# Causal masking of the first score pass (s1) and its row maximum, with the constants they use

A Trainium2 kernel in raw Bass, reviewed for correctness before it was run.

## The reference

~~~python
import numpy as np
import jax
import jax.numpy as jnp
def _softmax(x, axis=-1):
    return jax.nn.softmax(x, axis=axis)
def _gelu(x):
    return jax.nn.gelu(x, approximate=True)
def _silu(x):
    return jax.nn.silu(x)
def _sigmoid(x):
    return jax.nn.sigmoid(x)
def _layernorm(x, axis=-1, eps=1e-05):
    m = jnp.mean(x, axis=axis, keepdims=True)
    v = jnp.var(x, axis=axis, keepdims=True)
    return (x - m) / jnp.sqrt(v + eps)
def _scatter_add(tgt, idx, src, axis=0):
    return tgt.at[idx].add(src)
def _segment_sum(src, seg, n):
    return jax.ops.segment_sum(src, seg, n)
kernel_name = 'mk_adaln_d1_jaxref_r8_37b329'
def setup_inputs(seed: int=0):
    np.random.seed(seed)
    _w = jnp.asarray
    def _L0_attn_setup():
        import jax, jax.numpy as jnp
        import numpy as np
        import math
        H = 16
        N_EMBD = 128
        EPS = 1e-05
        key = jax.random.key(seed)
        ks = jax.random.split(key, 6)
        B, T, C = (2, 256, 128)
        x = jax.random.normal(ks[0], (B, T, C), dtype=jnp.float32)
        s = 0.02
        Wq = jax.random.normal(ks[1], (C, N_EMBD), dtype=jnp.float32) * s
        Wk = jax.random.normal(ks[2], (C, N_EMBD), dtype=jnp.float32) * s
        Wv = jax.random.normal(ks[3], (C, N_EMBD), dtype=jnp.float32) * s
        Wo = jax.random.normal(ks[4], (N_EMBD, C), dtype=jnp.float32) * s
        return {'x': x, 'Wq': Wq, 'bq': jnp.zeros((N_EMBD,), jnp.float32), 'Wk': Wk, 'bk': jnp.zeros((N_EMBD,), jnp.float32), 'Wv': Wv, 'bv': jnp.zeros((N_EMBD,), jnp.float32), 'Wo': Wo, 'bo': jnp.zeros((C,), jnp.float32), 'gamma': jnp.ones((C,), jnp.float32), 'beta': jnp.zeros((C,), jnp.float32)}
    _L0_attn_in = _L0_attn_setup()
    def _L0_ffn_setup():
        import jax, jax.numpy as jnp
        import numpy as np
        TOP_K = 2
        NUM_EXPERTS = 8
        key = jax.random.key(seed)
        ks = jax.random.split(key, 8)
        h, d, ds, E = (128, 64, 128, NUM_EXPERTS)
        s = 1.0 / np.sqrt(h)
        return {'x': jax.random.normal(ks[0], (2, 256, h), jnp.float32), 'router': jax.random.normal(ks[1], (h, E), jnp.float32) * s, 'experts_gate': jax.random.normal(ks[2], (E, h, d), jnp.float32) * s, 'experts_up': jax.random.normal(ks[3], (E, h, d), jnp.float32) * s, 'experts_down': jax.random.normal(ks[4], (E, d, h), jnp.float32) * (1.0 / np.sqrt(d)), 'shared_gate': jax.random.normal(ks[5], (h, ds), jnp.float32) * s, 'shared_up': jax.random.normal(ks[6], (h, ds), jnp.float32) * s, 'shared_down': jax.random.normal(ks[7], (ds, h), jnp.float32) * (1.0 / np.sqrt(ds))}
    _L0_ffn_in = _L0_ffn_setup()
    _L0_c = _w((lambda *s: np.random.randn(*s).astype(np.float32) * 0.05)(8, 128))
    _L0_wmod = _w((lambda *s: np.random.randn(*s).astype(np.float32) * 0.05)(128, 6 * 128) * 128 ** (-0.5))
    _d = {'L0_attn_x': _L0_attn_in['x'], 'L0_attn_Wq': _L0_attn_in['Wq'], 'L0_attn_bq': _L0_attn_in['bq'], 'L0_attn_Wk': _L0_attn_in['Wk'], 'L0_attn_bk': _L0_attn_in['bk'], 'L0_attn_Wv': _L0_attn_in['Wv'], 'L0_attn_bv': _L0_attn_in['bv'], 'L0_attn_Wo': _L0_attn_in['Wo'], 'L0_attn_bo': _L0_attn_in['bo'], 'L0_attn_gamma': _L0_attn_in['gamma'], 'L0_attn_beta': _L0_attn_in['beta'], 'L0_ffn_router': _L0_ffn_in['router'], 'L0_ffn_experts_gate': _L0_ffn_in['experts_gate'], 'L0_ffn_experts_up': _L0_ffn_in['experts_up'], 'L0_ffn_experts_down': _L0_ffn_in['experts_down'], 'L0_ffn_shared_gate': _L0_ffn_in['shared_gate'], 'L0_ffn_shared_up': _L0_ffn_in['shared_up'], 'L0_ffn_shared_down': _L0_ffn_in['shared_down'], 'L0_c': _L0_c, 'L0_wmod': _L0_wmod}
    _x0 = _d['L0_attn_x']
    _d['L0_attn_x'] = jax.random.normal(jax.random.fold_in(jax.random.key(seed), 1), (8, 512, 128), dtype=_x0.dtype)
    del _x0
    return _d
def reference(L0_attn_x, L0_attn_Wq, L0_attn_bq, L0_attn_Wk, L0_attn_bk, L0_attn_Wv, L0_attn_bv, L0_attn_Wo, L0_attn_bo, L0_attn_gamma, L0_attn_beta, L0_ffn_router, L0_ffn_experts_gate, L0_ffn_experts_up, L0_ffn_experts_down, L0_ffn_shared_gate, L0_ffn_shared_up, L0_ffn_shared_down, L0_c, L0_wmod):
    def _L0_attn_ref(x, Wq, bq, Wk, bk, Wv, bv, Wo, bo, gamma, beta):
        import jax, jax.numpy as jnp
        import numpy as np
        import math
        H = 16
        N_EMBD = 128
        EPS = 1e-05
        B, T, _ = x.shape
        Dh = N_EMBD // H
        def split_heads(y):
            return y.reshape(B, T, H, Dh).transpose(0, 2, 1, 3)
        q = split_heads(x @ Wq + bq)
        k = split_heads(x @ Wk + bk)
        v = split_heads(x @ Wv + bv)
        att = jnp.einsum('bhtd,bhsd->bhts', q, k) * (1.0 / math.sqrt(Dh))
        causal = jnp.tril(jnp.ones((T, T), dtype=bool))
        att = jnp.where(causal[None, None], att, -jnp.inf)
        att = jax.nn.softmax(att, axis=-1)
        o = jnp.einsum('bhts,bhsd->bhtd', att, v)
        o = o.transpose(0, 2, 1, 3).reshape(B, T, N_EMBD)
        y = o @ Wo + bo
        mu = jnp.mean(y, axis=-1, keepdims=True)
        var = jnp.var(y, axis=-1, keepdims=True)
        return (y - mu) * jax.lax.rsqrt(var + EPS) * gamma + beta
    def _L0_ffn_ref(x, router, experts_gate, experts_up, experts_down, shared_gate, shared_up, shared_down):
        import jax, jax.numpy as jnp
        import numpy as np
        TOP_K = 2
        NUM_EXPERTS = 8
        b, s, h = x.shape
        E = router.shape[1]
        shared_act = jax.nn.silu(jnp.einsum('bsh,hd->bsd', x, shared_gate))
        shared_up_out = jnp.einsum('bsh,hd->bsd', x, shared_up)
        shared_out = jnp.einsum('bsd,dh->bsh', shared_act * shared_up_out, shared_down)
        router_probs = jax.nn.softmax(jnp.einsum('bsh,he->bse', x, router), axis=-1)
        topk_probs, topk_idx = jax.lax.top_k(router_probs, TOP_K)
        coef = jnp.sum(jax.nn.one_hot(topk_idx, E, dtype=x.dtype) * topk_probs[..., None], axis=2)
        coef = coef.reshape(b * s, E)
        x_flat = x.reshape(b * s, h)
        gate = jnp.einsum('th,ehd->etd', x_flat, experts_gate)
        up = jnp.einsum('th,ehd->etd', x_flat, experts_up)
        expert_out = jnp.einsum('etd,edh->eth', jax.nn.silu(gate) * up, experts_down)
        routed = jnp.einsum('eth,te->th', expert_out, coef)
        return routed.reshape(b, s, h) + shared_out
    x = L0_attn_x
    mod = (_silu(L0_c) @ L0_wmod).reshape(L0_c.shape[0], 6, 1, -1)
    sa, ca, ga, sb, cb, gb = (mod[:, 0], mod[:, 1], mod[:, 2], mod[:, 3], mod[:, 4], mod[:, 5])
    ga = (2 * (ga >= 0) - 1) * jnp.maximum(jnp.abs(ga), 0.25)
    gb = (2 * (gb >= 0) - 1) * jnp.maximum(jnp.abs(gb), 0.25)
    h = _layernorm(x, axis=-1) * (1 + ca) + sa
    x = x + ga * _L0_attn_ref(h, L0_attn_Wq, L0_attn_bq, L0_attn_Wk, L0_attn_bk, L0_attn_Wv, L0_attn_bv, L0_attn_Wo, L0_attn_bo, L0_attn_gamma, L0_attn_beta)
    h = _layernorm(x, axis=-1) * (1 + cb) + sb
    x = x + gb * _L0_ffn_ref(h, L0_ffn_router, L0_ffn_experts_gate, L0_ffn_experts_up, L0_ffn_experts_down, L0_ffn_shared_gate, L0_ffn_shared_up, L0_ffn_shared_down)
    return x
_drawn_inputs = setup_inputs
def setup_inputs(seed=0):
    import zlib
    import numpy as np
    out = dict(_drawn_inputs(seed))
    spreads = {'L0_attn_bq': (0.0, 0.8),
     'L0_attn_bk': (0.0, 0.8),
     'L0_attn_bv': (0.0, 0.1),
     'L0_attn_bo': (0.0, 0.1),
     'L0_attn_gamma': (1.0, 0.2),
     'L0_attn_beta': (0.0, 0.359)}
    factors = {'L0_attn_Wq': 8.0, 'L0_attn_Wk': 8.0, 'L0_attn_Wv': 3.871}
    for name, (base, spread) in spreads.items():
        noise = np.random.default_rng([zlib.crc32(name.encode()), seed]).standard_normal(out[name].shape)
        drawn = base * np.exp(spread * noise) if base else spread * noise
        out[name] = jnp.asarray(drawn.astype(out[name].dtype))
    for name, factor in factors.items():
        out[name] = (out[name] * factor).astype(out[name].dtype)
    return out
~~~

## The kernel before

This version passed the check below.

Parts that the change does not touch are left out, as marked.

~~~python
from contextlib import ExitStack
import numpy as np
import concourse.bass as bass
from concourse import mybir
F32 = mybir.dt.float32
BF16 = mybir.dt.bfloat16
ALU = mybir.AluOpType
ACT = mybir.ActivationFunctionType
AX_X = mybir.AxisListType.X
P = 128
B = 8
T = 512
TT = T // P
C = 128
H = 16
DH = C // H
GH = 4
G = H // GH
PARTS = 3
KROWS = PARTS * PARTS * DH
MROWS = KROWS + PARTS
SROWS = PARTS * DH
E = 8
DE = 64
FB = E * DE // P
MB = FB + 1
VC = 32
EPS = 1e-5
SCALE = DH ** -0.5
NEXT_UP = 1.1 * 2.0 ** -24
MASKED = -3.0e38
# ... lines 32 to 36 left out
P_AT = {0: 0, 3: 512, 1: 640, 2: 1024}
P_LEN = 1280
PV_ORDER = [(0, 1), (1, 2), (3, 2), (2, 3)]
SELECT_AFTER = (3, 7, 9)
SELECTS = len(SELECT_AFTER)
EXTRA = {
# ... lines 43 to 61 left out
LAST = ["y", "ystat", "yn", "x2", "x2stat", "x2n", "x2t", "lg", "route", "prob", "above", "rank",
        "g0", "u0", "g1", "g2", "u1", "g3", "ct", "u2", "c0", "g4", "c1", "u3", "u4", "c2", "c3",
        "down0", "down1", "down2", "down3", "down4", "fin"]
PV_STEPS = [13, 1, 2, 2]
STEPS = 15
S1_STEPS = [0, 0, 2, 2, 3, 5, 5, 7, 8, 9, 10]
S2_STEPS = [4, 6, 6, 8, 8, 9, 10, 10, 12, 13]
LATER = {
# ... lines 70 to 111 left out
PROLOGUE = [(0, *numbered(name)) for name in (
    "xin", "xs", "cond", "xn", "late", "xt", "gates0", "q", "gates1", "k", "gates2", "stack", "v", "gates3")]
KINDS = {-1: PROLOGUE, 0: slots(False, True, True), **{b: slots(True, True, True) for b in range(1, B - 1)},
         B - 1: slots(True, True, False), B: slots(True, False, False)}
LOOP = (1, B - 1)
MISC_TASKS = ("o", "ot", "y", "x2t", "lg", "ct", "c", "xt", "q", "k", "v", "max")
# ... lines 118 to 153 left out
def block_kernel(nc, x, Wq, bq, Wk, bk, Wv, bv, Wo, bo, gamma, beta, router, w_gate, w_up, w_down,
                 sh_gate, sh_up, sh_down, cond, wmod, out):
    q_scr = nc.dram_tensor("q_scr", [P, PARTS, T], BF16, kind="Internal").ap()
    k_scr = [nc.dram_tensor(f"k_scr{r}", [P, PARTS, T], BF16, kind="Internal").ap()
             for r in range(PARTS)]
    with ExitStack() as ctx:
        def sb(name, shape, dt=F32):
            return ctx.enter_context(nc.sbuf_tensor(name, shape, dt))
        def bank(name):
            return ctx.enter_context(nc.psum_tensor(name, [P, 512], F32))
        def sem(name):
            return ctx.enter_context(nc.semaphore(name))
        s1_bank = [bank("s1_bank0"), bank("s1_bank1")]
        s2_bank = [bank("s2_bank0"), bank("s2_bank1")]
        pv_bank, misc, gate_bank, up_bank = (bank(x) for x in ("pv_bank", "misc", "gate_bank", "up_bank"))
        misc_tok = misc[:, :].rearrange("p (t c) -> p t c", t=TT)
        misc_bf = misc[:, :].bitcast(BF16)
        wq, wk, wv, wo = (sb(x, [P, C]) for x in ("wq", "wk", "wv", "wo"))
        wg, wu = sb("wg", [P, MB * P]), sb("wu", [P, MB * P])
        wd = sb("wd", [P, MB, C])
        w_router = sb("w_router", [P, P])
        bq_col, bk_col = sb("bq_col", [P, 1]), sb("bk_col", [P, 1])
        bv_col, bv_rep = sb("bv_col", [P, 1]), sb("bv_rep", [P, P])
        wo_sum, wo_mean, bo_sum, bo_mean = (sb(x, [P, 1]) for x in ("wo_sum", "wo_mean", "bo_sum", "bo_mean"))
        bo_row, gamma_row, beta_row = (sb(x, [P, C]) for x in ("bo_row", "gamma_row", "beta_row"))
        wmod_sb = sb("wmod_sb", [P, 6 * C])
        cond_sb, cond_t, cond_s = (sb(x, [B, P]) for x in ("cond_sb", "cond_t", "cond_s"))
        cond_T = sb("cond_T", [P, B])
        cond_rep = sb("cond_rep", [P, B, P])
        mod_cols = sb("mod_cols", [P, 4, B])
        gate_a, gate_b = sb("gate_a", [P, B, C]), sb("gate_b", [P, B, C])
        gate_sign, gate_abs = sb("gate_sign", [P, B, C]), sb("gate_abs", [P, B, C])
        gamma_a, beta_a = sb("gamma_a", [P, B, C]), sb("beta_a", [P, B, C])
        ident, ident_bf = sb("ident", [P, P]), sb("ident_bf", [P, P], BF16)
        causal = sb("causal", [P, P], BF16)
        pick = sb("pick", [P, FB, 2, DE], BF16)
        neg_half = sb("neg_half", [P, TT])
        zero_row = sb("zero_row", [1, 512], BF16)
        x_in, x_n = sb("x_in", [P, TT, C]), sb("x_n", [P, TT, C])
        h1T = sb("h1T", [P, T])
        q_parts, k_parts = sb("q_parts", [P, PARTS, T], BF16), sb("k_parts", [P, PARTS, T], BF16)
        q_rest, k_rest = sb("q_rest", [P, T]), sb("k_rest", [P, T])
        q_stack, k_stack = sb("q_stack", [P, H, T], BF16), sb("k_stack", [P, H, T], BF16)
        v_aug = [sb(f"v_aug{i}", [P, TT, H, VC]) for i in range(2)]
        row_max = [sb(f"row_max{i}", [P, PARTS, GH, TT]) for i in range(2)]
        max_rows = sb("max_rows", [PARTS * GH * TT, P], BF16)
        probs = [sb(f"probs{i}", [P, GH, P_LEN]) for i in range(2)]
        u_sb = sb("u_sb", [P, T])
        denom = sb("denom", [P, TT * GH])
        o_tok = sb("o_tok", [P, TT, C])
        oT = sb("oT", [P, T])
        x_res, y_sb, x2, x2_n = (sb(x, [P, TT, C]) for x in ("x_res", "y_sb", "x2", "x2_n"))
        h2T = sb("h2T", [P, T])
        stats = {k: sb(f"stats_{k}", [P, TT, 6]) for k in ("x", "x2")}
        mean_var = {k: sb(f"mean_var_{k}", [P, TT, 2]) for k in ("x", "x2")}
        var_eps = {k: sb(f"var_eps_{k}", [P, TT]) for k in ("x", "y", "x2")}
        rstd = {k: sb(f"rstd_{k}", [P, TT]) for k in ("x", "y", "x2")}
        y_sq, square = sb("y_sq", [P, TT]), sb("square", [P, TT, C])
        wd_b = sb("wd_b", [P, MB, C])
        lmax, esum, erec = (sb(x, [P, TT]) for x in ("lmax", "esum", "erec"))
        logit, expo, rank, coef, coef_rest = (
            sb(x, [P, TT, E]) for x in ("logit", "expo", "rank", "coef", "coef_rest"))
# ... lines 216 to 260 left out
        QKV_DMAS, ROW_DMAS, FFN_DMAS = 5, 4, 11
        Q_DMAS = 2 * PARTS
        SCR_DMAS = 1 + 1 + 2 * (PARTS - 1)
        GATE_USES = MB + 1
        ROUTE_STEPS = 6
# ... lines 266 to 284 left out
        def _(sp):
# ... lines 286 to 288 left out
            for dst, src in ((wq, Wq), (wk, Wk), (wv, Wv)):
                sp.dma_start(dst[:, :], src).then_inc(qkv_in, 16)
            sp.dma_start(bq_col[:, :], bq.unsqueeze(1)).then_inc(qkv_in, 16)
            sp.dma_start(bk_col[:, :], bk.unsqueeze(1)).then_inc(qkv_in, 16)
            def load_stacks(it, g, written=scr_written):
                need(sp, s2_written, it * (G * U2) + U2 * (g + 1 - G))
# ... lines 295 to 301 left out
            def run(it, s, name, a):
# ... lines 303 to 318 left out
                        if done is first_written:
                            sp.wait_ge(minus_ones, 1)
                            load_stacks(0, 0, first_written)
                    if isinstance(it, int) and it < 0:
                        load_stacks(0, 1)
                if name == "load" and s < 2:
                    load_stacks(it, s + 2)
                if name == "load" and s >= 2 and has_next(it):
                    load_stacks(it + 1, s - 2)
                if name == "max":
                    sp.wait_ge(misc_read, misc_at(it, (s, "max", 0)) + 1)
                    sp.dma_start(q_stack[KROWS:MROWS, GH * s:GH * s + GH, :].rearrange("p h (b t) -> p (h b) t", t=P),
                                 max_rows[:, :]).then_inc(max_landed, 16)
                if name == "fin":
                    sp.wait_ge(gate_read, it * GATE_USES)
                    sp.dma_start(tok(out, it - 1), out_sb[:, :, :]).then_inc(stored, 16)
            def has_next(it):
                return not isinstance(it, int) or it < B - 1
            walk(sp, "sp", run)
            sp.wait_ge(stored, 16 * B)
        @block.gpsimd
        def _(pool):
            nc.gpsimd.memset(ident[:, :], 0.0)
            nc.gpsimd.memset(neg_half[:, :], -0.5)
            nc.gpsimd.memset(zero_row[:, :], 0.0)
            nc.gpsimd.memset(ident_bf[:, :], 0.0)
            nc.gpsimd.memset(w_router[:, :], 0.0)
            nc.gpsimd.memset(causal[:, :], 0.0).then_inc(const_step, 1)
            pool.wait_ge(const_step, 1)
            for m in (ident, ident_bf):
                final = nc.gpsimd.affine_select(out=m[:, :], in_=m[:, :], compare_op=ALU.not_equal, fill=1.0,
                                               base=0, pattern=[[-1, P]], channel_multiplier=1)
            final = nc.gpsimd.affine_select(out=causal[:, :], in_=causal[:, :], compare_op=ALU.is_ge, fill=MASKED,
                                           base=0, pattern=[[-1, P]], channel_multiplier=1)
            final.then_inc(const_done, 1)
            def late_constants():
                nc.gpsimd.memset(pick[:, :, :, :], 0.0)
                nc.gpsimd.memset(coef_parts[:, :, :], 0.0)
                for va in v_aug:
                    final = nc.gpsimd.memset(va[:, :, :, :], 0.0)
                final.then_inc(const_step, 1)
                pool.wait_ge(const_step, 2)
                for va in v_aug:
                    final = nc.gpsimd.memset(va[:, :, :, DH:DH + 1], 1.0)
                final.then_inc(const_step, 1)
                for part in range(PARTS):
                    pool.wait_ge(const_step, 3 + part)
                    nc.gpsimd.affine_select(out=pick[:, :, :, :], in_=pick[:, :, :, :], compare_op=ALU.not_equal,
                                            fill=1.0, base=-part * E, pattern=[[-2, FB], [-1, 2], [0, DE]],
                                            channel_multiplier=1).then_inc(const_step, 1)
                pool.wait_ge(const_step, 3 + PARTS)
            def inv_std(key, mv_sem, ve_sem, rstd_sem, b1):
                need_all(pool, (const_done, 1), (mv_sem, b1))
                nc.gpsimd.tensor_scalar(var_eps[key][:, :], mean_var[key][:, :, 1], EPS, None, ALU.add).then_inc(ve_sem, 1)
                pool.wait_ge(ve_sem, b1)
                nc.gpsimd.tensor_tensor(rstd[key][:, :], var_eps[key][:, :], neg_half[:, :], ALU.pow).then_inc(rstd_sem, 1)
            def split_rest(it, name, parts, rest, second, done):
                need_all(pool, (const_done, 1), (misc_read, misc_at(it, name) + 1), (scr_written, it * (16 * SCR_DMAS) + 16 * SCR_DMAS))
                nc.gpsimd.tensor_scalar(parts[:, 1, :], rest[:, :], 1.0, None, ALU.mult).then_inc(second, 1)
                pool.wait_ge(second, it + 2)
                nc.gpsimd.tensor_tensor(parts[:, 2, :], rest[:, :], parts[:, 1, :], ALU.subtract).then_inc(done, 1)
            def run(it, s, name, a):
                if name == "xs":
                    inv_std("x", x_mv, x_ve, x_rstd, it + 2)
                if name == "xn" and not first(it):
                    need_all(pool, (const_done, 1), (x_rstd, it + 2))
                    for t in range(TT):
                        final = nc.gpsimd.tensor_scalar(x_n[:, t, :], x_in[:, t, :], mean_var["x"][:, t, 0:1],
                                                       rstd["x"][:, t:t + 1], ALU.subtract, ALU.mult)
                    final.then_inc(x_norm, 1)
# ... lines 389 to 398 left out
                if name == "c" and not last(it):
                    pool.wait_ge(misc_read, misc_at(it, (s, "c", a)) + 1)
                    pool.wait_ge(up_read, it * MB + (a + 1 - MB))
                    nc.gpsimd.tensor_tensor(hidden[:, a, :], hidden[:, a, :], coef_sb[:, :], ALU.mult).then_inc(weighted, 1)
                if name == "q" and not first(it):
                    split_rest(it, (s, "q", 0), q_parts, q_rest, q_second, q_split)
# ... lines 405 to 417 left out
                if name == "ystat":
                    need_all(pool, (const_done, 1), (y_squares, it))
                    nc.gpsimd.tensor_scalar(var_eps["y"][:, :], y_sq[:, :], 1.0 / C, EPS, ALU.mult, ALU.add).then_inc(y_ve, 1)
                    pool.wait_ge(y_ve, it)
                    nc.gpsimd.tensor_tensor(rstd["y"][:, :], var_eps["y"][:, :], neg_half[:, :], ALU.pow).then_inc(y_rstd, 1)
                if name == "x2stat":
                    inv_std("x2", x2_mv, x2_ve, x2_rstd, it)
                if name == "ot":
                    pool.wait_ge(xres_in, it * 16)
                    pool.wait_ge(vec_setup, 1)
                    nc.gpsimd.tensor_tensor(x_res[:, :, :], x_res[:, :, :], over_tiles(beta_a[:, it - 1, :]),
                                            ALU.add).then_inc(xres_ready, 1)
                if name == "rank":
                    c = coef[:, :, :]
                    cp = [coef_parts[:, :, E * k:E * k + E] for k in range(PARTS)]
                    need_all(pool, (const_done, 1), (coef_ready, it))
                    nc.gpsimd.tensor_scalar(cp[0], c, 1.0, None, ALU.mult).then_inc(coef_step, 1)
                    pool.wait_ge(coef_step, it * 3 - 2)
                    nc.gpsimd.tensor_tensor(coef_rest[:, :, :], c, cp[0], ALU.subtract).then_inc(coef_step, 1)
                    need_all(pool, (const_done, 1), (coef_step, it * 3 - 1))
                    nc.gpsimd.tensor_scalar(cp[1], coef_rest[:, :, :], 1.0, None, ALU.mult).then_inc(coef_step, 1)
                    pool.wait_ge(coef_step, it * 3)
                    nc.gpsimd.tensor_tensor(cp[2], coef_rest[:, :, :], cp[1], ALU.subtract).then_inc(coef_split, 1)
            walk(pool, "pool", run)
        @block.scalar
        def _(act):
            act.wait_ge(cond_in, 32)
            nc.scalar.activation(cond_t[:, :], cond_sb[:, :], ACT.Tanh, scale=0.5).then_inc(ct_step, 1)
            act.dma_start(bv_col[:, :], bv.unsqueeze(1)).then_inc(rows_in, 16)
            for dst, src in ((gamma_row, gamma), (beta_row, beta), (bo_row, bo)):
                act.dma_start(dst[:, :], src.unsqueeze(0).to_broadcast([P, C])).then_inc(rows_in, 16)
            act.dma_start(wo[:, :], Wo).then_inc(ffn_in, 16)
            act.wait_ge(const_done, 1)
            act.dma_start(w_router[:, 0:E], router).then_inc(ffn_in, 16)
            for dst, experts, shared in ((wg, w_gate, sh_gate), (wu, w_up, sh_up)):
                act.dma_start(dst[:, 0:FB * P].rearrange("p (e d) -> p e d", e=E),
                              experts.rearrange("e h d -> h e d")).then_inc(ffn_in, 16)
                act.dma_start(dst[:, FB * P:MB * P], shared).then_inc(ffn_in, 16)
            for m in range(FB):
                act.dma_start(wd[:, m, :], w_down[2 * m:2 * m + 2].rearrange("e d h -> (e d) h")).then_inc(ffn_in, 16)
# ... lines 458 to 464 left out
            def run(it, s, name, a):
# ... lines 466 to 468 left out
                if name == "xt":
                    act.wait_ge(misc_written, misc_at(it, (s, "xt", 0)) + 1)
                    nc.scalar.activation(h1T[:, :], misc[:, :], ACT.Identity, scale=mod_cols[:, 1, it + 1].unsqueeze(1),
                                         bias=mod_cols[:, 0, it + 1].unsqueeze(1)).then_inc(misc_read, 1)
                if name == "q":
                    part_first(it, (s, "q", 0), bq_col, q_parts, q_first)
                if name == "k":
                    part_first(it, (s, "k", 0), bk_col, k_parts, k_first)
                if name == "v":
                    act.wait_ge(misc_written, misc_at(it, (s, "v", 0)) + 1)
                    need(act, pv_done, it * G)
                    if first(it):
                        act.wait_ge(const_step, 3)
                    nc.scalar.activation(v_aug[(it + 1) % 2][:, :, :, 0:DH],
                                         misc[:, :].rearrange("p (t h d) -> p t h d", t=TT, h=H),
                                         ACT.Copy).then_inc(misc_read, 1)
                if name == "s2":
# ... lines 486 to 493 left out
                    else:
                        dst = pr[:, h:h + 2, P_AT[2]:P_AT[2] + 256]
                        src = src.rearrange("p (a b) -> p a b", a=2)
                    nc.scalar.activation(dst, src, ACT.Exp, scale=SCALE).then_inc(exp_done, 1)
                if name == "uev":
                    act.wait_ge(pv_done, it * G + (s - 1))
# ... lines 500 to 513 left out
                if name == "x2t":
                    act.wait_ge(misc_written, misc_at(it, (s, "x2t", 0)) + 1)
                    nc.scalar.activation(h2T[:, :], misc[:, :], ACT.Identity, scale=mod_cols[:, 3, it - 1].unsqueeze(1),
                                         bias=mod_cols[:, 2, it - 1].unsqueeze(1)).then_inc(misc_read, 1)
                if name == "ystat":
                    act.wait_ge(misc_read, misc_at(it, (s_of(it, "y"), "y", 0)) + 1)
# ... lines 520 to 532 left out
                if name == "g":
                    act.wait_ge(gate_written, it * MB + (a + 1 - MB))
                    if a > 0:
                        act.wait_ge(gate_read, it * GATE_USES + (a - GATE_USES))
                    nc.scalar.activation(tanh_sb[:, :], gate_of(it, a)[:, :], ACT.Tanh, scale=0.5).then_inc(tanh_ready, 1)
            walk(act, "act", run)
        @block.vector
        def _(dve):
            nc.vector.memset(k_stack[64:MROWS, :, :].rearrange("p h t -> p (h t)").bitcast(F32),
                             float(np.array([0xBF80BF80], np.uint32).view(np.float32)[0])).then_inc(minus_ones, 1)
            def condition():
# ... lines 544 to 550 left out
                nc.vector.tensor_scalar(mod_cols[:, 1::2, :], up_bank[:, 2 * B:4 * B].rearrange("p (j b) -> p j b", j=2),
                                        1.0, None, ALU.add).then_inc(ct_step, 1)
                dve.wait_ge(ct_step, 5)
                nc.vector.tensor_copy(cond_rep[:, :, :], cond_T[:, :].unsqueeze(2).to_broadcast([P, B, P])).then_inc(ct_step, 1)
            def gates(i):
                dve.wait_ge(cond_mm, 3 + i)
# ... lines 557 to 560 left out
            def modulation(i):
# ... lines 562 to 566 left out
                if i in (0, 2):
                    nc.vector.tensor_scalar(gate_sign[:, :, :], gate[:, :, :], 0.0, 2.0, ALU.is_ge, ALU.mult).then_inc(ct_step, 1)
                    dve.wait_ge(ct_step, at + 1)
                    nc.vector.tensor_scalar(gate_sign[:, :, :], gate_sign[:, :, :], -1.0, None, ALU.add).then_inc(ct_step, 1)
                if i in (1, 3):
                    nc.vector.tensor_tensor(gate_abs[:, :, :], gate[:, :, :], gate_sign[:, :, :], ALU.mult).then_inc(ct_step, 1)
# ... lines 573 to 575 left out
                if i == 4:
# ... lines 577 to 580 left out
                    nc.vector.tensor_tensor(beta_a[:, :, :], gate_a[:, :, :],
                                            beta_row[:, :].unsqueeze(1).to_broadcast([P, B, C]), ALU.mult).then_inc(vec_setup, 1)
                    dve.wait_ge(vec_setup, 1)
            def centre(i):
                if i == 0:
                    dve.wait_ge(ffn_in, 16 * FFN_DMAS)
                    nc.vector.reduce_sum(wo_sum[:, :], wo[:, :], AX_X).then_inc(centred, 1)
                    nc.vector.reduce_sum(bo_sum[:, :], bo_row[:, :], AX_X).then_inc(centred, 1)
                    nc.vector.tensor_copy(bv_rep[:, :], bv_col[:, 0:1].to_broadcast([P, P]))
                    dve.wait_ge(centred, 2)
# ... lines 591 to 595 left out
                if i == 1:
                    dve.wait_ge(bias_mm, 1)
                    nc.vector.tensor_tensor(bo_row[:, :], gate_bank[:, 0:C], bo_row[:, :], ALU.add).then_inc(centred, 1)
            def layer_stats(key, src, st_sem, mv_sem, b1):
                for t in range(TT):
# ... lines 601 to 605 left out
                final.then_inc(mv_sem, 1)
            def normalise(key, dst, src, rstd_sem, norm_sem, b1):
                dve.wait_ge(rstd_sem, b1)
                for t in range(TT):
# ... lines 610 to 612 left out
            def rest_of(it, name, col, parts, rest, part_ready, split):
                dve.wait_ge(part_ready, it + 2)
                need(dve, split, it + 1)
                if first(it):
                    dve.wait_ge(qkv_in, 16 * QKV_DMAS)
                nc.vector.scalar_tensor_tensor(rest[:, :], misc[:, :], col[:, 0:1], parts[:, 0, :], ALU.add,
                                               ALU.subtract).then_inc(misc_read, 1)
                if first(it):
# ... lines 621 to 623 left out
                    dve.wait_ge(second, 1)
                    nc.vector.tensor_tensor(parts[:, 2, :], rest[:, :], parts[:, 1, :], ALU.subtract).then_inc(split, 1)
            def run(it, s, name, a):
                if name == "xs":
                    dve.wait_ge(x_in_ready, it * 16 + 32)
                    layer_stats("x", x_in, x_stats, x_mv, it + 2)
                if name == "cond":
                    condition()
                if name == "gates":
                    gates(a)
                if name == "mod":
                    modulation(a)
                if name == "centre":
                    centre(a)
                if name == "xn" and first(it):
                    normalise("x", x_n, x_in, x_rstd, x_norm, 1)
                if name == "q":
                    rest_of(it, name, bq_col, q_parts, q_rest, q_first, q_split)
                if name == "k":
                    rest_of(it, name, bk_col, k_parts, k_rest, k_first, k_split)
                if name == "s1":
                    u = U1 * s + a
                    h, nh, qt = S1_UNITS[a]
                    dve.wait_ge(s1_written, it * (G * U1) + (u + 1))
                    if a == 0:
                        need(dve, max_landed, it * (16 * G) + 16 * (s - 1))
                    w = P * (qt + 1)
                    nc.vector.reduce_max(row_max[s % 2][:, 0, h:h + nh, qt],
                                         s1_bank[u % 2][:, 0:nh * w].rearrange("p (h k) -> p h k", h=nh),
                                         AX_X).then_inc(s1_reduced, 1)
                if name == "msplit":
                    z = row_max[s % 2][:, :, :, :].rearrange("p k h t -> p k (h t)")
                    n2 = it * (G * 2) + 2 * s
                    dve.wait_ge(s1_reduced, it * (G * U1) + U1 * (s + 1))
                    nc.vector.tensor_tensor(z[:, 1, :], z[:, 0, :], upper(z[:, 0, :]), ALU.subtract).then_inc(max_step, 1)
                    dve.wait_ge(max_step, n2 + 1)
                    nc.vector.tensor_tensor(z[:, 2, :], z[:, 1, :], upper(z[:, 1, :]), ALU.subtract).then_inc(max_step, 1)
                if name == "o":
                    g = (s - 2) % G
                    dve.wait_ge(misc_written, misc_at(it, (s, "o", 0)) + 1)
                    if g == 0 and not (isinstance(it, int) and it == 0):
                        dve.wait_ge(misc_written, misc_at(it, (s_of(it, "ot"), "ot", 0)) + 1)
                    view = misc[:, :].rearrange("p (c v) -> p c v", v=VC)
                    nc.vector.reciprocal(denom[:, :].unsqueeze(2), view[:, :, DH:DH + 1]).then_inc(denom_ready, 1)
                    dve.wait_ge(denom_ready, it * G + (s - 1))
                    nc.vector.tensor_tensor(
                        o_tok[:, :, GH * DH * g:GH * DH * (g + 1)].rearrange("p t (h d) -> p t h d", h=GH),
                        misc[:, :].rearrange("p (t h v) -> p t h v", t=TT, h=GH)[:, :, :, 0:DH],
                        denom[:, :].rearrange("p (t h) -> p t h", t=TT).unsqueeze(3).to_broadcast([P, TT, GH, DH]),
                        ALU.mult).then_inc(misc_read, 1)
                if name == "y":
                    k = misc_at(it, (s, "y", 0)) + 1
                    dve.wait_ge(misc_written, k)
                    if it == 1:
                        dve.wait_ge(centred, 7)
                    nc.vector.tensor_tensor(y_sb[:, :, :], misc_tok, over_tiles(bo_row[:, :]), ALU.add).then_inc(misc_read, 1)
                if name == "yn":
                    dve.wait_ge(y_rstd, it)
# ... lines 682 to 685 left out
                if name == "x2":
                    dve.wait_ge(y_scaled, it)
                    dve.wait_ge(xres_ready, it)
                    nc.vector.tensor_tensor(x2[:, :, :], y_sb[:, :, :], x_res[:, :, :], ALU.add).then_inc(x2_ready, 1)
                if name == "x2stat":
                    dve.wait_ge(x2_ready, it)
# ... lines 692 to 694 left out
                if name == "route":
                    dve.wait_ge(misc_written, misc_at(it, (s_of(it, "lg"), "lg", 0)) + 1)
                    lg = misc_tok[:, :, 0:E]
                    nc.vector.reduce_max(lmax[:, :], lg, AX_X).then_inc(lmax_ready, 1)
                    dve.wait_ge(lmax_ready, it)
                    nc.vector.tensor_tensor(logit[:, :, :], lg, lmax[:, :].unsqueeze(2).to_broadcast([P, TT, E]),
                                            ALU.subtract).then_inc(misc_read, 1)
                if name == "prob":
                    r0 = it * ROUTE_STEPS - ROUTE_STEPS
                    dve.wait_ge(expo_ready, it)
                    nc.vector.reduce_sum(esum[:, :], expo[:, :, :], AX_X).then_inc(route_step, 1)
                    dve.wait_ge(route_step, r0 + 1)
                    nc.vector.reciprocal(erec[:, :], esum[:, :]).then_inc(route_step, 1)
# ... lines 708 to 711 left out
                    nc.vector.scalar_tensor_tensor(prob[:, :, E:2 * E], prob[:, :, 0:E], NEXT_UP, prob[:, :, 0:E],
                                                   ALU.mult, ALU.add).then_inc(route_step, 1)
                if name == "above":
                    r0 = it * ROUTE_STEPS - ROUTE_STEPS
# ... lines 716 to 719 left out
                if name == "rank":
                    r0 = it * ROUTE_STEPS - ROUTE_STEPS
                    dve.wait_ge(route_step, r0 + 5)
                    nc.vector.reduce_sum(rank[:, :, :], above[:, :, :, :], AX_X).then_inc(route_step, 1)
                    dve.wait_ge(route_step, r0 + 6)
                    nc.vector.scalar_tensor_tensor(coef[:, :, :], rank[:, :, :], 1.5, prob[:, :, 0:E], ALU.is_lt,
# ... lines 726 to 740 left out
                if name == "fin":
                    need(dve, stored, it * 16 - 16)
                    dve.wait_ge(down_written, it)
                    nc.vector.tensor_tensor(out_sb[:, :, :], down_of(it)[:, :].rearrange("p (t c) -> p t c", t=TT),
                                            x2[:, :, :], ALU.add).then_inc(gate_read, 1)
            walk(dve, "dve", run)
        @block.tensor
        def _(pe):
            def condition():
                pe.wait_ge(const_done, 1)
                pe.wait_ge(ct_step, 2)
                nc.tensor.transpose(pv_bank[:, 0:B], cond_s[:, :], ident[0:B, 0:B]).then_inc(cond_mm, 1)
                pe.wait_ge(ct_step, 3)
                for i, j in enumerate((0, 3, 1, 4)):
# ... lines 755 to 766 left out
            def take_misc(it, task):
                need(pe, misc_read, misc_at(it, task))
            def transposes(dst, src, idn):
                for t in range(TT):
                    final = nc.tensor.transpose(dst[:, P * t:P * (t + 1)], src(t), idn[:, :])
                return final
            def run(it, s, name, a):
# ... lines 774 to 777 left out
                if name == "centre" and a == 1:
                    pe.wait_ge(centred, 6)
                    nc.tensor.matmul(gate_bank[:, 0:C], bv_rep[:, :], wo[:, :], start=True, stop=True).then_inc(bias_mm, 1)
                if name == "v" and isinstance(it, int) and it == 0:
                    pe.wait_ge(ffn_in, 16 * FFN_DMAS)
                    pe.wait_ge(const_step, 3 + PARTS)
                if name == "q" and isinstance(it, int):
                    pe.wait_ge(qkv_in, 16 * QKV_DMAS)
                if name == "xt":
                    pe.wait_ge(x_norm, it + 2)
                    take_misc(it, (s, "xt", 0))
                    transposes(misc, lambda t: x_n[:, t, :], ident).then_inc(misc_written, 1)
                if name in ("q", "k"):
                    take_misc(it, (s, name, 0))
                    nc.tensor.matmul(misc[:, :], (wq if name == "q" else wk)[:, :], h1T[:, :],
                                     start=True, stop=True).then_inc(misc_written, 1)
                if name == "v":
                    take_misc(it, (s, "v", 0))
                    for t in range(TT):
                        final = nc.tensor.matmul(misc_tok[:, t, :], h1T[:, P * t:P * (t + 1)], wv[:, :],
                                                start=True, stop=True)
                    final.then_inc(misc_written, 1)
                if name == "s1":
                    u = U1 * s + a
                    h0, nh, qt = S1_UNITS[a]
                    if a == 0:
                        if isinstance(it, int) and it == 0 and s == 0:
                            pe.wait_ge(gates_read, 4)
                        pe.wait_ge(stacked[s], it * (16 * Q_DMAS) + 16 * Q_DMAS)
                    need(pe, s1_reduced, it * (G * U1) + (u - 1))
                    w = P * (qt + 1)
                    dst = s1_bank[u % 2]
                    for i in range(nh):
                        h = GH * s + h0 + i
                        nc.tensor.matmul(dst[:, w * i:w * (i + 1)], q_stack[0:KROWS, h, P * qt:P * (qt + 1)],
                                         k_stack[0:KROWS, h, 0:w], start=True, stop=False)
                        final = nc.tensor.matmul(dst[:, w * (i + 1) - P:w * (i + 1)], ident_bf[:, :], causal[:, :],
                                                start=False, stop=True)
                    final.then_inc(s1_written, 1)
                if name == "s2":
                    u = U2 * (s - 1) + a
                    g = (s - 1) % G
                    if a == 0:
                        pe.wait_ge(max_landed, it * (16 * G) + 16 * s)
                    need(pe, exp_done, it * (G * U2) + (u - 1))
                    dst, at = s2_bank[u % 2], 0
                    for h, j in S2_UNITS[a]:
                        w = T - P * j
                        hh = GH * g + h
                        final = nc.tensor.matmul(dst[:, at:at + w], k_stack[0:MROWS, hh, P * j:P * (j + 1)],
                                                q_stack[0:MROWS, hh, P * j:T], start=True, stop=True)
                        at += w
                    final.then_inc(s2_written, 1)
                if name == "pv":
                    n = s - 1 if a == 0 else s - 2
                    g = n % G
                    j, units = PV_ORDER[a]
                    pe.wait_ge(probs_ready, it * (G * SELECTS) + (SELECTS * n + units))
                    if a == 0:
                        need(pe, u_ready, it * G + (s - 1))
                        pe.wait_ge(misc_read, v_use(it - (s == 0)) + 1)
                    for h in range(GH):
                        final = nc.tensor.matmul(pv_bank[VC * h:VC * (h + 1), P * j:T], v_aug[(it - (n < 0)) % 2][:, j, GH * g + h, :],
                                                probs[g % 2][:, h, P_AT[j]:P_AT[j] + T - P * j],
                                                start=(a == 0), stop=(a == len(PV_ORDER) - 1))
                    if a == len(PV_ORDER) - 1:
                        final.then_inc(pv_done, 1)
                if name == "max":
                    need_all(pe, (const_done, 1), (max_step, it * (G * 2) + 2 * (s + 1)), (misc_read, misc_at(it, (s, "max", 0))))
                    nc.tensor.transpose(misc_bf[0:PARTS * GH * TT, 0:P],
                                        upper(row_max[s % 2][:, :, :, :].rearrange("p k h t -> p (k h t)")),
                                        ident_bf[:, :]).then_inc(misc_written, 1)
                if name == "o":
                    pe.wait_ge(u_ready, it * G + (s - 1))
# ... lines 852 to 874 left out
                if name == "ct":
                    pe.wait_ge(coef_split, it)
                    take_misc(it, (s, "ct", 0))
                    transposes(misc_bf, lambda t: coef_parts[:, t, :], ident_bf).then_inc(misc_written, 1)
                if name == "g":
                    if a == 0:
# ... lines 881 to 885 left out
                    elif a == 1:
                        pe.wait_ge(s1_reduced, it * (G * U1))
                    else:
                        pe.wait_ge(gate_read, it * GATE_USES + (max(a - 1, 0) - GATE_USES))
                    nc.tensor.matmul(gate_of(it, a)[:, :], wg[:, P * a:P * (a + 1)], h2T[:, :], start=True,
                                     stop=True).then_inc(gate_written, 1)
                if name == "u":
                    if not last(it):
                        need(pe, up_read, it * MB + (a - MB))
                    elif a == 1:
                        pe.wait_ge(s1_reduced, it * (G * U1))
                    else:
                        pe.wait_ge(up_read, it * MB + (max(a - 1, 0) - MB))
                    nc.tensor.matmul(up_of(it, a)[:, :], wu[:, P * a:P * (a + 1)], h2T[:, :], start=True,
                                     stop=True).then_inc(up_written, 1)
                if name == "c":
                    take_misc(it, (s, "c", a))
                    nc.tensor.matmul(misc[:, :], pick[:, a, :, :].rearrange("p a b -> p (a b)"), coef_T[:, :],
                                     start=True, stop=True).then_inc(misc_written, 1)
                if name == "down":
                    m = (a + FB) % MB
# ... lines 907 to 923 left out
_INS = ["L0_attn_x", "L0_attn_Wq", "L0_attn_bq", "L0_attn_Wk", "L0_attn_bk", "L0_attn_Wv", "L0_attn_bv",
# ... lines 925 to 927 left out
def kernel(**inputs):
# ... lines 929 to 933 left out
    for name in _INS:
        a = np.ascontiguousarray(inputs[name])
        arrays[f"in_{name}"] = a
        args.append(nc.dram_tensor(f"in_{name}", a.shape, mybir.dt.from_np(a.dtype), kind="ExternalInput").ap())
    args.append(nc.dram_tensor("out_x", (B, T, C), F32, kind="ExternalOutput").ap())
# ... lines 939 to 942 left out
~~~

## The change

The first pass of scores is needed only for its causal row maxima. The mask was added on the tensor engine by a second accumulating matmul of `ident_bf` and a bf16 `causal` tile for every head. This version drops that matmul. The vector engine now adds an fp32 mask row while it reads the scores from PSUM, and the same instruction takes the maximum through `accum_out`. One row, `causal_row`, holds zeros followed by the triangular block, so its last `w` columns serve every query tile.

~~~diff
--- before.py
+++ after.py
@@ -184,9 +184,9 @@
         gate_a, gate_b = sb("gate_a", [P, B, C]), sb("gate_b", [P, B, C])
         gate_sign, gate_abs = sb("gate_sign", [P, B, C]), sb("gate_abs", [P, B, C])
         gamma_a, beta_a = sb("gamma_a", [P, B, C]), sb("beta_a", [P, B, C])
         ident, ident_bf = sb("ident", [P, P]), sb("ident_bf", [P, P], BF16)
-        causal = sb("causal", [P, P], BF16)
+        causal_row, masked = sb("causal_row", [P, T]), sb("masked", [P, T])
         pick = sb("pick", [P, FB, 2, DE], BF16)
         neg_half = sb("neg_half", [P, TT])
         zero_row = sb("zero_row", [1, 512], BF16)
         x_in, x_n = sb("x_in", [P, TT, C]), sb("x_n", [P, TT, C])
@@ -342,14 +342,14 @@
             nc.gpsimd.memset(neg_half[:, :], -0.5)
             nc.gpsimd.memset(zero_row[:, :], 0.0)
             nc.gpsimd.memset(ident_bf[:, :], 0.0)
             nc.gpsimd.memset(w_router[:, :], 0.0)
-            nc.gpsimd.memset(causal[:, :], 0.0).then_inc(const_step, 1)
+            nc.gpsimd.memset(causal_row[:, :], 0.0).then_inc(const_step, 1)
             pool.wait_ge(const_step, 1)
             for m in (ident, ident_bf):
                 final = nc.gpsimd.affine_select(out=m[:, :], in_=m[:, :], compare_op=ALU.not_equal, fill=1.0,
                                                base=0, pattern=[[-1, P]], channel_multiplier=1)
-            final = nc.gpsimd.affine_select(out=causal[:, :], in_=causal[:, :], compare_op=ALU.is_ge, fill=MASKED,
+            final = nc.gpsimd.affine_select(out=causal_row[:, T - P:T], in_=causal_row[:, T - P:T], compare_op=ALU.is_ge, fill=MASKED,
                                            base=0, pattern=[[-1, P]], channel_multiplier=1)
             final.then_inc(const_done, 1)
             def late_constants():
                 nc.gpsimd.memset(pick[:, :, :, :], 0.0)
@@ -647,11 +647,14 @@
                     dve.wait_ge(s1_written, it * (G * U1) + (u + 1))
                     if a == 0:
                         need(dve, max_landed, it * (16 * G) + 16 * (s - 1))
                     w = P * (qt + 1)
-                    nc.vector.reduce_max(row_max[s % 2][:, 0, h:h + nh, qt],
-                                         s1_bank[u % 2][:, 0:nh * w].rearrange("p (h k) -> p h k", h=nh),
-                                         AX_X).then_inc(s1_reduced, 1)
+                    for i in range(nh):
+                        final = nc.vector.tensor_tensor_reduce(
+                            out=masked[:, w * i:w * (i + 1)], in0=s1_bank[u % 2][:, w * i:w * (i + 1)],
+                            in1=causal_row[:, T - w:T], scale=1.0, scalar=MASKED, op0=ALU.add, op1=ALU.max,
+                            accum_out=row_max[s % 2][:, 0, h + i, qt].unsqueeze(1))
+                    final.then_inc(s1_reduced, 1)
                 if name == "msplit":
                     z = row_max[s % 2][:, :, :, :].rearrange("p k h t -> p k (h t)")
                     n2 = it * (G * 2) + 2 * s
                     dve.wait_ge(s1_reduced, it * (G * U1) + U1 * (s + 1))
@@ -808,12 +811,10 @@
                     w = P * (qt + 1)
                     dst = s1_bank[u % 2]
                     for i in range(nh):
                         h = GH * s + h0 + i
-                        nc.tensor.matmul(dst[:, w * i:w * (i + 1)], q_stack[0:KROWS, h, P * qt:P * (qt + 1)],
-                                         k_stack[0:KROWS, h, 0:w], start=True, stop=False)
-                        final = nc.tensor.matmul(dst[:, w * (i + 1) - P:w * (i + 1)], ident_bf[:, :], causal[:, :],
-                                                start=False, stop=True)
+                        final = nc.tensor.matmul(dst[:, w * i:w * (i + 1)], q_stack[0:KROWS, h, P * qt:P * (qt + 1)],
+                                                k_stack[0:KROWS, h, 0:w], start=True, stop=True)
                     final.then_inc(s1_written, 1)
                 if name == "s2":
                     u = U2 * (s - 1) + a
                     g = (s - 1) % G
~~~

## The check

The check is the build for the chip, then a run in the instruction-level simulator with its race detector on. The run must end, and the outputs must be finite and agree with the reference within bounds. The ways it can end:

A. it passes
B. a data race: two accesses to the same memory (SBUF, PSUM or DRAM) that nothing orders, a PSUM bank conflict among them
C. a semaphore race: a wait that different increments can meet, or an increment or clear that is not ordered with a wait and can change what the wait sees
D. deadlock or hang: instructions wait on each other for ever, whether the build finds the cycle, the simulator stops, or the run times out
E. NaN or inf turns up in an output or on the way
F. wrong values: finite, but they differ from the reference by more than the check allows
G. a read of memory that was never written or still holds another tile's data, or an access out of bounds
H. the build refuses the kernel: no space, an operand or instruction that the hardware rules do not allow, or a check of the builder such as low-precision accumulation
I. the chip stops the program with an error

## The review, before the run

**Scratch `masked` (least trusted).** There is one `[P, T]` buffer, and only DVE writes it. Within a unit the slices `masked[:, w * i:w * (i + 1)]` are disjoint. Every unit starts again at column 0, so consecutive units overlap.

The candidate for ordering them is `dve.wait_ge(s1_written, it * (G * U1) + (u + 1))`. The tensor engine issues unit u after `need(pe, s1_reduced, it * (G * U1) + (u - 1))`. Take u = 0 and u = 1 of the first group:
- PE's unit 1 needs `s1_reduced >= 0`, so it can finish before DVE has reduced unit 0.
- DVE's wait for unit 1 is `s1_written >= 2`, which says nothing about DVE's own unit 0.
- In general, unit u+1 is ordered after unit u-1, which suits the two `s1_bank`s but not a single scratch.

`S1_STEPS = [0, 0, 2, 2, 3, 5, 5, ...]` puts units 0 and 1 in one step, so no other semaphore round trip can be counted on between them. Only DVE program order separates two writes to the same bytes.

The Trainium skill's VectorE page says the pipeline drain is not a data-visibility fence, although its measurements are of reads after writes. The base kernel guards even a same-engine write after write: `pool.wait_ge(const_step, 2)` stands between the zero and one memsets of `v_aug`. No shown DVE pair relies on program order for overlapping bytes. A detector that orders accesses only through semaphores reports this pair. Two scratches indexed by `u % 2`, or a wait on `s1_reduced` for the previous unit, would close it.

**`causal_row`.** Pool clears it, increments `const_step`, waits for 1, selects on the last P columns, and increments `const_done`. DVE does not wait on `const_done` directly in the `s1` branch. PE does so in `condition()` before any s1, and DVE then waits on `s1_written`. The chain is transitive. Safe.

**Mask geometry.** `causal_row[:, T - w:T]` with w = 128(qt+1) gives 128·qt zeros and then the triangle with p - j >= 0 kept. This matches the old placement at `w * (i + 1) - P`.

**`row_max`.** Each instruction writes its own `[P, 1]` column, `(0, h + i, qt)`. Reuse across `s % 2` still has the `max_landed` guard at a == 0. `msplit` still waits for all U1 reductions.

**Counts.** `final.then_inc(s1_reduced, 1)` fires once per unit whatever `nh` is, and PE increments `s1_written` once per unit. Waits of the form `it * (G * U1)`, including the late reuse by the g and u tasks, keep their totals. No new wait is added, so no new cycle of waits appears.

**PSUM.** Each head now uses `start=True, stop=True` on disjoint columns with no accumulation left, so the cleared written-bits do no harm. The `nh * w <= 512` columns are all written before DVE reads them. DVE reads one bank while PE fills the other.

**Operands.** `in0` is in PSUM and `in1` in SBUF, so the one-PSUM-input limit stated in the Trainium skill's PSUM page is kept. All operands are fp32, and `unsqueeze(1)` gives `[P, 1]`. The acceptance of add with max by `tensor_tensor_reduce` is not shown, which leaves a small build risk.

**Numerics.** Adding 0.0 leaves allowed scores exact. Masked scores become about -3.0e38, which is finite in fp32, and the diagonal is always allowed. The `scalar=MASKED` seed never wins the maximum. The values given to `msplit` should match the old ones.

**Space.** The change costs 4096 bytes per partition less the 256 of `causal`. The shown tensors sum to about 178 KB, and the omitted ones plausibly add about 22 KB. That should stay under 208 KiB.

Chances: A 0.32, B 0.56, C 0.01, D 0.01, E 0.01, F 0.02, G 0.01, H 0.05, I 0.01.
Forecast: B.

## The result

The version failed with a data race.

~~~text
RaceCondition: Single-core race (core 0)
WRITE(masked) without proper synchronization with prior op WRITE(masked) which is DVE instruction #29, but this WRITE is only synchronized with DVE instructions through #28.
Prior Instruction I-2617 : DVE TENSOR_TENSOR_REDUCE_ADD_MAX wait:S[s1_written]>=1 out=[dt.float32@masked_set:[[512, 128], [1, 512]], dt.float32@row_max0_set+3:[[48, 128], [1, 1]]] in=[dt.float32@s1_bank0_set:[[512, 128], [1, 512]], dt.float32@causal_row_set:[[512, 128], [1, 512]], -300000000000000000000000000000000000000, 1] isa_opcode=174 verify=True op_name=TENSOR_TENSOR_REDUCE_ADD_MAX rd1_en=True subdim=0 shape=CustomDveShape.TTSS imm2=0.0 row=1 perf_max=0 stateful=False 
Current Instruction I-2619 : DVE TENSOR_TENSOR_REDUCE_ADD_MAX wait:S[s1_written]>=2 out=[dt.float32@masked_set:[[512, 128], [1, 512]], dt.float32@row_max0_set+7:[[48, 128], [1, 1]]] in=[dt.float32@s1_bank1_set:[[512, 128], [1, 512]], dt.float32@causal_row_set:[[512, 128], [1, 512]], -300000000000000000000000000000000000000, 1] isa_opcode=174 verify=True op_name=TENSOR_TENSOR_REDUCE_ADD_MAX rd1_en=True subdim=0 shape=CustomDveShape.TTSS imm2=0.0 row=1 perf_max=0 stateful=False 
~~~

## The repair

A later version passed the same check. Against the failing version:

~~~diff
--- before.py
+++ after.py
@@ -179,19 +179,19 @@
         wmod_sb = sb("wmod_sb", [P, 6 * C])
         cond_sb, cond_t, cond_s = (sb(x, [B, P]) for x in ("cond_sb", "cond_t", "cond_s"))
         cond_T = sb("cond_T", [P, B])
         cond_rep = sb("cond_rep", [P, B, P])
         mod_cols = sb("mod_cols", [P, 4, B])
         gate_a, gate_b = sb("gate_a", [P, B, C]), sb("gate_b", [P, B, C])
         gate_sign, gate_abs = sb("gate_sign", [P, B, C]), sb("gate_abs", [P, B, C])
         gamma_a, beta_a = sb("gamma_a", [P, B, C]), sb("beta_a", [P, B, C])
         ident, ident_bf = sb("ident", [P, P]), sb("ident_bf", [P, P], BF16)
-        causal_row, masked = sb("causal_row", [P, T]), sb("masked", [P, T])
+        causal_row = sb("causal_row", [P, T])
         pick = sb("pick", [P, FB, 2, DE], BF16)
         neg_half = sb("neg_half", [P, TT])
         zero_row = sb("zero_row", [1, 512], BF16)
         x_in, x_n = sb("x_in", [P, TT, C]), sb("x_n", [P, TT, C])
         h1T = sb("h1T", [P, T])
         q_parts, k_parts = sb("q_parts", [P, PARTS, T], BF16), sb("k_parts", [P, PARTS, T], BF16)
         q_rest, k_rest = sb("q_rest", [P, T]), sb("k_rest", [P, T])
         q_stack, k_stack = sb("q_stack", [P, H, T], BF16), sb("k_stack", [P, H, T], BF16)
         v_aug = [sb(f"v_aug{i}", [P, TT, H, VC]) for i in range(2)]
@@ -644,19 +644,19 @@
                 if name == "s1":
                     u = U1 * s + a
                     h, nh, qt = S1_UNITS[a]
                     dve.wait_ge(s1_written, it * (G * U1) + (u + 1))
                     if a == 0:
                         need(dve, max_landed, it * (16 * G) + 16 * (s - 1))
                     w = P * (qt + 1)
                     for i in range(nh):
                         final = nc.vector.tensor_tensor_reduce(
-                            out=masked[:, w * i:w * (i + 1)], in0=s1_bank[u % 2][:, w * i:w * (i + 1)],
+                            out=s1_bank[u % 2][:, w * i:w * (i + 1)], in0=s1_bank[u % 2][:, w * i:w * (i + 1)],
                             in1=causal_row[:, T - w:T], scale=1.0, scalar=MASKED, op0=ALU.add, op1=ALU.max,
                             accum_out=row_max[s % 2][:, 0, h + i, qt].unsqueeze(1))
                     final.then_inc(s1_reduced, 1)
                 if name == "msplit":
                     z = row_max[s % 2][:, :, :, :].rearrange("p k h t -> p k (h t)")
                     n2 = it * (G * 2) + 2 * s
                     dve.wait_ge(s1_reduced, it * (G * U1) + U1 * (s + 1))
                     nc.vector.tensor_tensor(z[:, 1, :], z[:, 0, :], upper(z[:, 0, :]), ALU.subtract).then_inc(max_step, 1)
                     dve.wait_ge(max_step, n2 + 1)
~~~

## Which parts matter

Each of these was run through the same check:

- only the part of the repair at lines 653 to 653 (from `out=masked[:, w * i:w * (i + 1)], in0=s1_bank[u % 2][:, w * i:w * (i +`) of the failing version: passed the check

## Why

The fault is the one scratch tile `masked` as the elementwise output of the new reduction. The line is `out=masked[:, w * i:w * (i + 1)], in0=s1_bank[u % 2][:, w * i:w * (i + 1)],`. The scores alternate between two banks through `u % 2`. The scratch does not alternate, so every unit writes again from column 0.

The message fits the first two units of the first trip.
- The prior instruction waits for `s1_written` >= 1. In `it * (G * U1) + (u + 1)` that means it = 0 and u = 0.
- It writes 512 columns of `masked` and element 3 of `row_max0`. With `[P, PARTS, GH, TT]` and TT = 4, that is part 0, head 0, qt 3, so w = 512 and the unit holds one head.
- The current instruction waits for `s1_written` >= 2, so u = 1. It reads `s1_bank1`, writes element 7 (head 1, qt 3), and writes the same 512 columns of `masked`.

No semaphore orders the two writes. The tensor engine may start unit u once `need(pe, s1_reduced, it * (G * U1) + (u - 1))` holds. For u = 1 that is `s1_reduced` >= 0, which is true before unit 0 has been reduced. The second increment of `s1_written` therefore carries no news of DVE's reduction of unit 0. In the `s1` branch DVE waits for nothing else before unit 1, because the `max_landed` guard applies only at a == 0. The checker does not take DVE's program order as ordering for these two writes. It reports #29, the unit 0 write, as outside what the current write is synchronised with, "only synchronized with DVE instructions through #28".

The repair changes line 653 so that the output goes back into `s1_bank[u % 2]`, over the scores just read. Units u and u+1 then write different banks. Units u and u+2 share a bank, and the existing chain orders them:
- DVE finishes unit u and increments `s1_reduced` to u+1.
- PE's unit u+2 requires at least u+1.
- DVE's unit u+2 waits for `s1_written` >= u+3, which PE raises only after that.

Within a unit the column slices are disjoint. PE's next matmul into the bank has `start=True`, so it overwrites the masked values. The outputs are fp32, which suits a DVE write to PSUM.

This is a cure and not a silencing. The overlapping buffer is out of use, and each later `s1` unit's reuse of a bank lies behind a semaphore round trip that the kernel already had.

Line 653 alone passed the check, so it is sufficient. Removing `masked` from the `sb(...)` line plays no part in the fix; it only frees 2048 bytes per partition.

Two scratches indexed by `u % 2` should gain the same chain (not run). A DVE wait on `s1_reduced` for the previous unit before each write should also order the pair (not run).

The evidence does not settle whether any other fault stood behind this first report in the failing version. The passing run of line 653 alone shows that none that the check can see survives that edit.

## On a chip

Probably only the checker objects: both writes come from DVE, no line reads `masked`, and each reduction puts its maximum in its own `row_max` column, so the order of the two writes cannot reach a result. This rests on the code. The Trainium skill's VectorE page reports stale same-engine reads after writes, but shows no measurement of two overlapping writes.

## The review in hindsight

The review was right in letter and cause. The deciding step was counting the handshake with small numbers: "PE's unit 1 needs `s1_reduced >= 0`, so it can finish before DVE has reduced unit 0." From that it drew the general rule that "unit u+1 is ordered after unit u-1, which suits the two `s1_bank`s but not a single scratch". The tool named exactly that pair, with waits of 1 and 2.

It then used the base kernel's own guard, `pool.wait_ge(const_step, 2)` between overlapping memsets, as evidence that program order on one engine is not relied on. That turned a possible objection into a forecast.

One thing it left unsaid is that `masked` is never read. The fault is therefore one of ordering under the checker and not a path to wrong values.

The small build risk it kept for `tensor_tensor_reduce` with add and max is closed by the run, which reached that instruction.

## What to carry to other kernels

When an instruction gains an output that nobody reads, treat that output as a buffer like any other and find what orders each write with the one before it. A handshake sized for two alternating banks orders unit u with unit u+2 and not with unit u+1, so a single scratch beside it is not covered. In this run the checker reported two overlapping DVE writes that no semaphore orders, although one engine issued both; it passed the base kernel's accumulating matmuls on the tensor engine, which write the same columns with no semaphore between them. The repair sent the unwanted output to a buffer that already alternates under the handshake, and here that needed no new semaphore. Before doing the same elsewhere, check that nobody still needs the old contents of that buffer and that the engine may write that dtype there.
